# A change to a kernel

A Trainium2 kernel in raw Bass. Each change is traced through the code before it is run; then its result is given, and at the end why.

## The inputs

From the reference program:

~~~python
kernel_name = 'mk_prb_d4_jaxref_r8_6cdce6'
~~~

The reference program's inputs, by name, type and shape:

~~~text
L0_attn_x: float32 [2, 512, 256]
L0_attn_q_kernel: float32 [256, 256]
L0_attn_k_kernel: float32 [256, 64]
L0_attn_v_kernel: float32 [256, 64]
L0_attn_out_kernel: float32 [256, 256]
L0_ffn_router_w: float32 [256, 8]
L0_ffn_w1: float32 [8, 256, 512]
L0_ffn_v1: float32 [8, 256, 512]
L0_ffn_w2: float32 [8, 512, 256]
L1_attn_wq: float32 [256, 256]
L1_attn_bq: float32 [256]
L1_attn_wk: float32 [256, 256]
L1_attn_bk: float32 [256]
L1_attn_wv: float32 [256, 256]
L1_attn_bv: float32 [256]
L1_attn_wo: float32 [256, 256]
L1_attn_bo: float32 [256]
L1_ffn_SU_ug: float32 [256]
L1_ffn_SU_dp: float32 [1024]
L1_ffn_Wscale_ug: float32 [2048]
L1_ffn_Wscale_dp: float32 [256]
L1_ffn_W_up: float32 [1024, 256]
L1_ffn_W_gate: float32 [1024, 256]
L1_ffn_W_down: float32 [256, 1024]
L2_attn_Wq: float32 [256, 256]
L2_attn_bq: float32 [256]
L2_attn_Wk: float32 [256, 256]
L2_attn_bk: float32 [256]
L2_attn_Wv: float32 [256, 256]
L2_attn_bv: float32 [256]
L2_attn_Wo: float32 [256, 256]
L2_attn_bo: float32 [256]
L2_ffn_Wg: float32 [8, 256]
L2_ffn_W1: float32 [8, 128, 256]
L2_ffn_W2: float32 [8, 256, 128]
L2_ffn_W3: float32 [8, 128, 256]
L2_ffn_bias: float32 [8]
L3_attn_W_qkvz: float32 [256, 12288]
L3_attn_W_ba: float32 [256, 64]
L3_attn_conv_kernel: float32 [4, 1, 8192]
L3_attn_A_log: float32 [32]
L3_attn_dt_bias: float32 [32]
L3_attn_norm_weight: float32 [128]
L3_attn_W_out: float32 [4096, 256]
L3_ffn_lut: float32 [16]
L3_ffn_gate_idx: int32 [688, 256]
L3_ffn_up_idx: int32 [688, 256]
L3_ffn_down_idx: int32 [256, 688]
~~~

## The kernel

This version passes the check below. Parts that the changes do not touch are left out, as marked.

~~~python
from contextlib import ExitStack
import numpy as np
import concourse.bass as bass
from concourse import mybir
F32 = mybir.dt.float32
I32 = mybir.dt.int32
U32 = mybir.dt.uint32
ALU = mybir.AluOpType
ACT = mybir.ActivationFunctionType
AX = mybir.AxisListType
P = 128
B, T, C = 2, 512, 256
N = B * T
KC = C // P
TT = N // P
NH, HD = 16, 16
HP = 32
HG = P // HP
NG = NH // HG
# ... lines 20 to 37 left out
    def buf(self, name, shape, dtype=F32):
        return self.ctx.enter_context(self.nc.sbuf_tensor(f"{self.name}_{name}", shape, dtype))
# ... lines 40 to 42 left out
def layer_norm(nc, name, ps, x, xn, mean_of, ident, ahead=None):
    with Stage(nc, name) as s:
        square = s.buf("square", [P, KC, N])
# ... lines 46 to 48 left out
        var_ready, std_ready, rstd_ready, spread, normed = (
            s.sem("var_ready"), s.sem("std_ready"), s.sem("rstd_ready"), s.sem("spread"), s.sem("normed"))
        eps_ready = s.sem("eps_ready")
        ST = T // P
        with nc.Block() as block:
# ... lines 54 to 59 left out
            def _(pe):
# ... lines 61 to 72 left out
                for b in range(B):
                    pe.wait_ge(rstd_ready, b + 1)
                    for q in range(ST):
                        tt = b * ST + q
# ... lines 77 to 80 left out
            def _(dve):
# ... lines 82 to 92 left out
                for b in range(B):
                    dve.wait_ge(spread, b + 1)
                    dve.wait_ge(squared, KC * (b + 1))
                    for k in range(KC):
                        part = slice(b * T, (b + 1) * T)
                        dve.tensor_tensor(xn[:, k, part], xn[:, k, part], ps[:, 2 * B + b, :],
                                          ALU.mult).then_inc(normed, 1)
# ... lines 100 to 118 left out
    def __init__(self, s, d, weights, first, entries, buf=None):
        self.weights, self.first, self.d = weights, first, d
        buf = buf or s.buf
# ... lines 122 to 137 left out
        part = slice(q * LOOKED // 4, (q + 1) * LOOKED // 4)
# ... lines 139 to 144 left out
class Routing:
# ... lines 146 to 159 left out
        self.pick, self.part = s.buf("pick", [P, TOP, TT, E_ALL]), s.buf("part", [P, TOP, TT, E_ALL])
# ... lines 161 to 202 left out
        for tt in range(TT):
# ... lines 204 to 207 left out
    def turn_rows(self, pe, ps, bank, xn, ident, p):
        if p >= 2:
            pe.wait_ge(self.row_ready, p - 1)
        for tt in (2 * p, 2 * p + 1):
            for k in range(KC):
                at = tt % 2 * C + k * P
# ... lines 214 to 229 left out
    def take_rows(self, act, ps, bank, p):
        act.wait_ge(self.rows_psum, p + 1)
        of = ps[:, bank, :].rearrange("p (t c) -> p t c", c=C)
        act.activation(self.row[:, :, 2 * p:2 * p + 2, 0:C], of.unsqueeze(1).broadcast_to([P, TOP, 2, C]),
                       ACT.Copy).then_inc(self.row_ready, 1)
# ... lines 235 to 246 left out
        for tt in range(TT):
# ... lines 248 to 250 left out
        for tt in range(TT):
# ... lines 252 to 321 left out
    def scatter(self, pool, tt):
# ... lines 323 to 327 left out
        for k in range(TOP):
            pool.indirect_dma_start(self.rows, bass.IndirectOffsetOnAxis(self.slots[:, k, tt:tt + 1], 0),
                                    self.row[:, k, tt, :], None).then_inc(self.scattered, 16)
# ... lines 331 to 334 left out
def rope_and_experts(nc, whole, ps, d, x, xn, ident, looked_up):
    with Stage(nc, "a0") as s:
        route = Routing(nc, s, whole, d, "f0", False)
        rows = route.rows
        FF = 512
        FT = FF // P
# ... lines 341 to 343 left out
        def at(name, shape, kb, dtype=F32):
# ... lines 345 to 347 left out
        rope, square = at("rope", [P, 2, T], 8), at("square", [P, 4, T], 12)
# ... lines 349 to 361 left out
        gated, gt = at("gated", [P, 2, FF], 139.5), at("gt", [P, 2, FT, P], 143.5)
# ... lines 363 to 387 left out
        ST = T // P
# ... lines 389 to 411 left out
        with nc.Block() as block:
            @block.sync
            def _(sp):
# ... lines 415 to 425 left out
                PARTS = ((0, "f0_w1", KC), (KC * FF, "f0_w3", KC), (2 * KC * FF, "f0_w2", FT))
                def load_part(e, j):
                    first, name, parts = PARTS[j]
# ... lines 429 to 645 left out
            def _(act):
# ... lines 647 to 652 left out
                for t in range(NT):
                    kind, b, g = tile(t)
                    act.wait_ge(proj_ready, t + 1)
                    act.activation(qk[:, b * NG + g, kind, :], ps[:, t % 3, :], ACT.Copy).then_inc(raw_ready, 1)
                    if t >= NG and g == 0:
                        act.wait_ge(summed, t // NG)
                    act.activation(square[:, g, :], ps[:, t % 3, :], ACT.Square).then_inc(sq_ready, 1)
# ... lines 660 to 672 left out
                def take_x(i):
# ... lines 674 to 676 left out
                    act.activation(xt[:, i % 2, :, :].rearrange("p k t -> p (k t)"),
                                   ps[:, XT, 0:C], ACT.Copy).then_inc(xt_ready, 1)
                def silu(i):
                    act.wait_ge(h_psum, i + 1)
                    if i >= 2:
                        act.wait_ge(gated_ready, i - 1)
                    act.activation(act_h[:, i % 2, :], ps[:, H1 + i % 2, :], ACT.Silu).then_inc(silu_ready, 1)
                def take_gated(i):
# ... lines 685 to 687 left out
                    act.activation(gt[:, i % 2, :, :].rearrange("p f t -> p (f t)"), ps[:, GT, :],
                                   ACT.Copy).then_inc(gt_ready, 1)
# ... lines 690 to 706 left out
            def _(pool):
                def add_squares(r):
                    pool.wait_ge(sq_ready, NG * r + 2)
                    pool.tensor_tensor(square[:, 0, :], square[:, 0, :], square[:, 1, :], ALU.add).then_inc(half_summed, 1)
                    pool.wait_ge(sq_ready, NG * r + 4)
                    pool.tensor_tensor(square[:, 2, :], square[:, 2, :], square[:, 3, :], ALU.add).then_inc(half_summed, 1)
# ... lines 713 to 715 left out
                    pool.tensor_tensor(squares[:, :], square[:, 0, :], square[:, 2, :], ALU.add).then_inc(summed, 1)
# ... lines 717 to 733 left out
                for tt in range(TT):
                    pool.wait_ge(probs_used, HG * (4 + 3 * tt))
# ... lines 736 to 744 left out
            def _(dve):
# ... lines 746 to 751 left out
                for b in range(B):
                    for g in range(NG):
                        first = (b * NG + g) * ST
                        of = ps[:, V_BANK, b * 256:(b + 1) * 256].rearrange("p (s g e) -> p s g e", s=ST, g=NG)
                        cp = dve.tensor_copy(values[:, first:first + ST, 0:HD], of[:, :, g, :])
                cp.then_inc(values_ready, 1)
# ... lines 758 to 799 left out
                def add_out(b, m):
                    dve.wait_ge(out_ready, b * KC + m + 1)
                    part = x[:, m, b * T:(b + 1) * T]
                    dve.tensor_tensor(part, part, ps[:, OUT_BANK[b * KC + m], :], ALU.add).then_inc(added, 1)
# ... lines 804 to 832 left out
def alibi_attention(nc, ps, d, x, xn, norm, then):
    with Stage(nc, "a1") as s:
# ... lines 835 to 874 left out
        ST = T // P
        UNITS = 2 * ST
        NI = B * NG
        ALL_UNITS = NI * UNITS
        SETS, RING = 3, 6
        Q_BANK, K_BANK = 6, 7
        TOP_ROW = HD + 2
# ... lines 882 to 885 left out
        with nc.Block() as block:
# ... lines 887 to 892 left out
            def _(pe):
# ... lines 894 to 911 left out
                def project_v(t):
# ... lines 913 to 915 left out
                    for half in range(2):
                        tt = 2 * t + half
# ... lines 918 to 1022 left out
            def _(act):
# ... lines 1024 to 1031 left out
                def take_top(i):
# ... lines 1033 to 1035 left out
                    act.activation(top_rows[:, i % 2, :], ps[:, Q_BANK, :], ACT.Copy).then_inc(top_taken, 1)
                def take_v(t):
# ... lines 1038 to 1040 left out
                    act.activation(values[:, 2 * t:2 * t + 2, :, 0:HD],
                                   ps[:, K_BANK, :].rearrange("p (t h e) -> p t h e", t=2, h=NH),
                                   ACT.Copy).then_inc(v_taken, 1)
# ... lines 1044 to 1055 left out
                def copy_mixed(i):
# ... lines 1057 to 1059 left out
                    act.activation(mixed[:, i % 2, :], ps[:, Q_BANK + i % 2, :], ACT.Copy).then_inc(mixed_ready, 1)
# ... lines 1061 to 1104 left out
            def _(dve):
# ... lines 1106 to 1108 left out
                def row_top(n):
# ... lines 1110 to 1113 left out
                    at = 2 * half * HP + TOP_ROW
# ... lines 1115 to 1128 left out
                for n in range(ALL_UNITS):
                    i, kt, half = pair(n)
                    dve.wait_ge(score_psum, n + 1)
                    at = ps[:, banks(ALL_UNITS + n), 0:P]
# ... lines 1133 to 1148 left out
def linear_and_experts(nc, whole, ps, d, x, xn, ident, norm, rows):
    with Stage(nc, "a2") as s:
# ... lines 1151 to 1153 left out
        FF = 128
# ... lines 1155 to 1168 left out
        XS, DEEP = 6, 3
        xs, xt = s.buf("xs", [P, XS, ROW]), s.buf("xt", [P, DEEP, KC, P])
        act_h, gated, gt = s.buf("act_h", [P, 2, FF]), s.buf("gated", [P, DEEP, FF]), s.buf("gt", [P, DEEP, P])
# ... lines 1172 to 1187 left out
        RING, ROW_BANK, ROUTE_BANK = 5, 5, 7
# ... lines 1189 to 1193 left out
        with nc.Block() as block:
# ... lines 1195 to 1217 left out
            def _(pe):
# ... lines 1219 to 1263 left out
                def turn_gated(i):
# ... lines 1265 to 1269 left out
                    pe.transpose(ps[:, GT[i % 2], 0:P], gated[:, i % DEEP, :], ident[:, :]).then_inc(gt_psum, 1)
# ... lines 1271 to 1300 left out
                def turn_sums(b):
                    for m in range(KC):
                        for q in range(TT // B):
                            tt = b * TT // B + q
                            pe.wait_ge(both_added, tt // 2 + 1)
# ... lines 1306 to 1313 left out
            def _(act):
# ... lines 1315 to 1319 left out
                for t in range(NT):
                    kind, m, b = tile(t)
                    act.wait_ge(proj_ready, t + 1)
                    at = ps[:, t % RING, :]
# ... lines 1324 to 1327 left out
                    act.activation(expo[:, n, :], at, ACT.Exp, bias=bias[:, kind, m:m + 1]).then_inc(exp_ready, 1)
                    act.activation(relu[:, n, :], at, ACT.Relu, bias=bias[:, kind, m:m + 1]).then_inc(relu_ready, 1)
                    n += 1
                def take_x(i):
# ... lines 1332 to 1334 left out
                    act.activation(xt[:, i % DEEP, :, :].rearrange("p k t -> p (k t)"), ps[:, XT[i % 2], 0:C],
                                   ACT.Copy).then_inc(xt_ready, 1)
                def silu(i):
                    act.wait_ge(h_psum, i + 1)
                    if i >= 2:
                        act.wait_ge(gated_ready, i - 1)
                    act.activation(act_h[:, i % 2, :], ps[:, H[i % 2], 0:FF], ACT.Silu).then_inc(silu_ready, 1)
# ... lines 1342 to 1357 left out
            def _(pool):
# ... lines 1359 to 1362 left out
                for tt in range(TT):
                    for k in range(TOP):
                        pool.indirect_dma_start(got[:, k, tt, :], None, y_dram, bass.IndirectOffsetOnAxis(
                            route.slots[:, k, tt:tt + 1], 0)).then_inc(got_loaded[tt // 2], 16)
# ... lines 1367 to 1431 left out
class HadamardWeights:
    INTER = 1024
    def __init__(self, s, d):
        FT = self.INTER // P
# ... lines 1436 to 1446 left out
        for to, of in ((self.su_ug, "f1_su_ug"), (self.had, "hadamard"), (self.su_dp, "f1_su_dp"),
                       (self.sc_up, "f1_sc_up"), (self.sc_gate, "f1_sc_gate"), (self.sc_dp, "f1_sc_dp")):
            sp.dma_start(to[:, :], d[of]).then_inc(self.small, 16)
        sp.dma_start(self.raw[:, :, :], d["f1_w_down"].rearrange("(f p) n -> p f n", p=P)).then_inc(self.down_loaded, 16)
        for to, of in ((self.gate, "f1_w_gate"), (self.up, "f1_w_up")):
# ... lines 1452 to 1454 left out
        for n, (of, to) in enumerate(((self.raw, self.mid), (self.mid, self.raw), (self.raw, self.mid))):
# ... lines 1456 to 1462 left out
def hadamard_layer(nc, s, ps, d, x, xn, looked_up, weights):
    INTER = 1024
    FT = INTER // P
# ... lines 1466 to 1472 left out
    act_h, gated = s.buf("act_h", [P, 2, T]), s.buf("gated", [P, 4, T])
# ... lines 1474 to 1480 left out
    with nc.Block() as block:
# ... lines 1482 to 1522 left out
        def _(act):
            for q in range(4):
                act.wait_ge(w_psum, q + 1)
                act.activation(w_down[:, 2 * q:2 * q + 2, :].rearrange("p f n -> p (f n)"), ps[:, 4 + q, :],
                               ACT.Copy, scale=1.0 / 32).then_inc(w_ready, 1)
# ... lines 1528 to 1537 left out
        def _(dve):
# ... lines 1539 to 1548 left out
            for t in range(TILES):
# ... lines 1550 to 1553 left out
                dve.scalar_tensor_tensor(gated[:, t % 4, :], ps[:, 2 + t % 2, :], sc_both[:, f:f + 1],
# ... lines 1555 to 1563 left out
KH, VPK = 16, 2
VH = KH * VPK
TAPS = 4
CH = T // P
PR = B * VPK
def delta_and_looked_up(nc, ps, d, x, xn, norm, looked_up):
    K_G, K_NBETA, K_BETA, K_NEG, K_LEFT, K_END, K_GC = range(7)
# ... lines 1571 to 1576 stand in the diff
    NB = P // SB
    Q4 = [slice(k * HP, (k + 1) * HP) for k in range(4)]
    FIRST, SECOND = slice(0, P // 2), slice(P // 2, P)
# ... lines 1580 to 1583 left out
    with Stage(nc, "a3") as s:
# ... lines 1585 to 1622 left out
        zs = s.buf("zs", [P, 2, TT, VPK * P])
        low, decay, grown = (s.buf(n, [P, PR, P]) for n in ("low", "decay", "grown"))
        gc_turned, gc_rows = s.buf("gc_turned", [P, 2, P]), s.buf("gc_rows", [P, 2, PR, P])
        v0, v0_off = s.buf("v0", [P, 3, PR, P]), s.buf("v0_off", [P, 3, PR, HP])
# ... lines 1627 to 1635 stand in the diff
        act_h = [of[:, :, :].rearrange("p r t -> p (r t)") for of in (sq, out_t)]
        f_gated = [of[:, :, :].rearrange("p r t -> p (r t)") for of in (xf, xnorm, state, rest)]
# ... lines 1638 to 1643 left out
        (filled_raw, cleared) = sems("filled_raw", "cleared")
# ... lines 1645 to 1658 left out
        (zh_ready, th_ready, wc_psum, wc_ready, c_psum, inv_ready) = sems(
            "zh_ready", "th_ready", "wc_psum", "wc_ready", "c_psum", "inv_ready")
        (ks_psum, rest_ready, x_psum, vnew_ready, o_psum, ds_psum, state_ready) = sems(
            "ks_psum", "rest_ready", "x_psum", "vnew_ready", "o_psum", "ds_psum", "state_ready")
        (xf_ready, sq_ready, var_ready, rstd_ready, xnorm_ready, ot_psum, ot_ready, y_psum, added) = sems(
# ... lines 1664 to 1669 left out
        BG, BK, BT, BO, BW, BZ, BH, BR = range(8)
# ... lines 1671 to 1678 left out
        def bank(n):
            return ps[:, n, :].rearrange("p (r t) -> p r t", r=PR)
        def narrow(n):
            return ps[:, n, 0:PR * HP].rearrange("p (r t) -> p r t", r=PR)
        def upper(n):
            return ps[:, n, PR * P // 2:].rearrange("p (r t) -> p r t", r=PR)
        def lower(n):
            return ps[:, n, 0:PR * P // 2].rearrange("p (r t) -> p r t", r=PR)
        def gate(kind, w, r):
            tt, vh = r // VPK * CH + w % CH, w // CH * VPK + r % VPK
# ... lines 1689 to 1691 left out
        def made(w):
            return 0 <= w < W
# ... lines 1694 to 1708 left out
        with nc.Block() as block:
            @block.sync
            def _(sp):
# ... lines 1712 to 1719 left out
                def spread(w):
                    sp.wait_ge(v0_ready, PR * (w + 1))
                    sp.dma_start(v_dram[w % 2, 0:P * PR * P].rearrange("(p r c) -> p r c", p=P, r=PR),
                                 v0[:, w % 3, :, :]).then_inc(v0_stored, 16)
                    if w >= 1:
                        sp.wait_ge(off_loaded, 64 * w)
                    for k in range(4):
                        of = slice(k * HP, k * HP + SB)
                        sp.dma_start(v0_off[of, w % 3, :, SB:],
                                     v0[of, w % 3, :, k * HP + SB:(k + 1) * HP]).then_inc(off_loaded, 16)
# ... lines 1730 to 1756 left out
                for w in range(-2, W):
# ... lines 1758 to 1763 left out
                        load_qkv(sp, h + 2)
# ... lines 1765 to 1771 stand in the diff
                        load_gates(w + 3)
# ... lines 1773 to 1776 left out
                for c in range(CH):
                    sp.wait_ge(added, W - CH + c + 1)
# ... lines 1779 to 1784 left out
            def _(pe):
# ... lines 1786 to 1793 left out
                def project_z(g, n, to):
# ... lines 1795 to 1801 stand in the diff
                                           start=k == 0, stop=k == KC - 1)
                    mm.then_inc(z_ready, 1)
                def part(w, n):
                    parts = parts_of(w)
                    if n >= len(parts):
                        return
                    if n % 2 == 0:
                        at = bg_parts.index(parts[n])
                        if at:
                            wait_part(pe, bg_parts[at - 1])
                    elif n == 1:
                        pe.wait_ge(v0_ready, PR * (w + 3))
                        pe.wait_ge(at_ready, w + 3)
                    else:
                        wait_part(pe, parts[n - 2])
                    g, t = parts[n]
                    if t < 8:
                        project(g, t, (BG, BK)[n % 2])
                    else:
                        project_z(g, t - 8, (BG, BK)[n % 2])
# ... lines 1822 to 1848 left out
                def join_a(w):
# ... lines 1850 to 1853 left out
                    for r in range(PR):
                        for q in Q4:
                            mm = pe.matmul(narrow(BW)[q, r, :], v0_off[q, w % 3, r, :], t_wide[q, 1, r, :],
                                           start=True, stop=True)
                    mm.then_inc(wa_psum, 1)
# ... lines 1859 to 1865 stand in the diff
                            pe.matmul(bank(BZ)[q, r, q], wa[q, r, :], t_wide[q, 0, r, :], start=True, stop=True)
                    for r in range(PR):
                        for k in range(3):
                            q, at_col = Q4[k], Q4[k % 2]
                            mm = pe.matmul(lower(BH)[q, r, at_col], t_wide[q, 0, r, :], wa[q, r, :],
                                           start=True, stop=True)
                    mm.then_inc(a_psum, 1)
                def join_b(w):
                    pe.wait_ge(tb_ready, w + 1)
                    for r in range(PR):
                        for k in (0, 2):
                            mm = pe.matmul(narrow(BW)[Q4[k + 1], r, :], v0[Q4[k], w % 3, r, Q4[k + 1]],
                                           tb[Q4[k], r, :], start=True, stop=True)
                    mm.then_inc(wb_psum, 1)
                def close_b(w):
                    pe.wait_ge(wb_ready, w + 1)
                    pe.wait_ge(za_ready, w + 1)
                    for r in range(PR):
                        for k in (0, 2):
                            pe.matmul(bank(BZ)[Q4[k], r, Q4[k + 1]], wb[Q4[k + 1], r, :], za[Q4[k + 1], r, :],
                                      start=True, stop=True)
# ... lines 1887 to 1905 stand in the diff
                    if w % CH == 0:
                        return
                    pe.wait_ge(state_ready, PR * grown_before(w))
                    for b in range(B):
                        mm = pe.matmul(bank(BR)[:, VPK * b:VPK * (b + 1), :], chunk(w, 1, b),
                                       state[:, VPK * b:VPK * (b + 1), :], start=True, stop=True)
                    mm.then_inc(ks_psum, 1)
                def solve(w):
                    if w % CH == 0:
                        pe.wait_ge(vrow_ready, w + 1)
                    else:
                        pe.wait_ge(rest_ready, PR * grown_before(w))
                    pe.wait_ge(inv_ready, w + 1)
                    for r in range(PR):
                        right = v_row[:, w % 4, r, :] if w % CH == 0 else rest[:, r, :]
                        mm = pe.matmul(bank(BR)[:, r, :], inv[:, w % 2, r, :], right, start=True, stop=True)
                    mm.then_inc(x_psum, 1)
                def ask(w):
                    if w >= 2:
                        pe.wait_ge(added, w - 1)
                    if w % CH == 0:
                        return
# ... lines 1928 to 1939 stand in the diff
                    if w % CH == CH - 1:
                        return
                    pe.wait_ge(vnew_ready, PR * (w + 1))
                    for r in range(PR):
                        mm = pe.matmul(bank(BR)[:, r, :], k_row[:, w % 4, r, :], v_new[:, r, :],
                                       start=True, stop=True)
                    mm.then_inc(ds_psum, 1)
                def turn_out(w):
                    if (w + 1) % CH == CH - 1:
                        pe.wait_ge(vnew_ready, PR * (w + 2))
                    elif w + 1 < W:
                        pe.wait_ge(state_ready, PR * grown_before(w + 2))
                    pe.wait_ge(xnorm_ready, w + 1)
                    for r in range(PR):
                        mm = pe.transpose(bank(BR)[:, r, :], xnorm[:, r, :], ident[:, :])
                    mm.then_inc(ot_psum, 1)
                def project_out(w):
                    if w % CH == 0:
                        pe.wait_ge(wo_loaded, 16 * (w // CH + 1))
                    pe.wait_ge(ot_ready, w + 1)
                    if w >= 1:
                        pe.wait_ge(added, w)
                    if w + 1 < W:
                        pe.wait_ge(xf_ready, w + 2)
                    for m in range(KC):
                        for v in range(VPK):
                            mm = pe.matmul(bank(BO)[:, B * m:B * (m + 1), :], w_out[:, v, m * P:(m + 1) * P],
                                           out_t[:, v::VPK, :], start=v == 0, stop=v == VPK - 1)
                    mm.then_inc(y_psum, 1)
# ... lines 1969 to 2054 left out
                for t in range(WF, F_TILES):
                    f_raise(t)
                    if t > WF:
# ... lines 2058 to 2100 stand in the diff
                    mt, b = order(g)[t // B], t % B
                    act.wait_ge(proj_ready, 8 * g + t + 1)
                    if g >= 1:
                        act.wait_ge(conv_ready, 4 * g - 3 + t // B if g >= 2 else 4)
# ... lines 2105 to 2111 stand in the diff
                    act.wait_ge(conv_ready, 4 * g + i + 1)
                    act.activation(qkv[:, g % 2, mt, :, :], qkv[:, g % 2, mt, :, :], ACT.Silu).then_inc(qkv_ready, 1)
                def part(w, n):
                    parts = parts_of(w)
                    if n < len(parts):
                        g, t = parts[n]
                        if t < 8:
                            copy_raw(g, t, (BG, BK)[n % 2])
                        else:
                            silu_z(g, t - 8, (BG, BK)[n % 2])
# ... lines 2122 to 2129 left out
                def make_values(w):
                    act.wait_ge(vrow_psum, w + 1)
                    act.activation(v_row[:, w % 4, :, :], bank(BT), ACT.Copy).then_inc(vrow_ready, 1)
                def make_keys(w):
                    act.wait_ge(krow_psum, w + 1)
                    for r in range(PR):
                        act.activation(k_row[:, w % 4, r, :], bank(BT)[:, r // VPK, :], ACT.Copy,
                                       scale=gate(K_LEFT, w, r)).then_inc(krow_ready, 1)
                def copy_tb(w):
                    act.wait_ge(a_psum, w + 1)
                    act.activation(tb[0:3 * HP, :, :], lower(BH)[0:3 * HP, :, 0:HP], ACT.Copy).then_inc(tb_ready, 1)
                def copy_wb(w):
                    act.wait_ge(wb_psum, w + 1)
# ... lines 2143 to 2155 stand in the diff
                        act.activation(v_new[:, r, :], bank(BR)[:, r, :], ACT.Copy,
                                       scale=gate(K_BETA, w, r)).then_inc(vnew_ready, 1)
                def square(w):
                    act.wait_ge(xf_ready, w + 1)
                    if w >= 1:
                        act.wait_ge(var_ready, w)
                    for r in range(PR):
                        act.activation(sq[:, r, :], xf[:, r, :], ACT.Square,
                                       accum_out=sums[:, r:r + 1]).then_inc(sq_ready, 1)
                def copy_out(w):
                    act.wait_ge(ot_psum, w + 1)
                    if w >= 1:
                        act.wait_ge(y_psum, w)
                    act.activation(out_t[:, :, :], bank(BR), ACT.Copy, scale=nw[:, 0:1]).then_inc(ot_ready, 1)
# ... lines 2170 to 2194 left out
                silu(0, 1)
# ... lines 2196 to 2200 left out
                silu(0, 2)
                f_silu(2)
                silu(0, 3)
# ... lines 2204 to 2216 left out
                for n in range(4):
# ... lines 2218 to 2230 stand in the diff
                    if made(w + 2):
                        make_values(w + 2)
                    if silus:
                        silu(w // CH + 1, 0)
# ... lines 2235 to 2257 stand in the diff
            @block.gpsimd
            def _(pool):
# ... lines 2260 to 2262 left out
                def root(w):
                    pool.wait_ge(var_ready, w + 1)
                    if w >= 1:
                        pool.wait_ge(xnorm_ready, w)
                    pool.tensor_tensor(rstd[:, :], var[:, :], half[:, :], ALU.pow).then_inc(rstd_ready, 1)
                def normed(w):
                    pool.wait_ge(rstd_ready, w + 1)
                    if w >= 1:
                        pool.wait_ge(ot_psum, w)
                    pool.tensor_tensor(xnorm[:, :, :], xf[:, :, :],
                                       rstd[:, :].unsqueeze(2).broadcast_to([P, PR, P]), ALU.mult
                                       ).then_inc(xnorm_ready, 1)
                def substitute(w):
# ... lines 2276 to 2292 left out
                                           ALU.add).then_inc(sub_step, 1)
# ... lines 2294 to 2305 stand in the diff
                    mt = order(g)[i]
# ... lines 2307 to 2329 left out
                def make_at(w):
# ... lines 2331 to 2337 stand in the diff
                    dve.wait_ge(kq_ready, w + 1)
                    dve.wait_ge(decay_ready, w + 1)
                    for r in range(PR):
                        dve.scalar_tensor_tensor(v0[:, w % 3, r, :], bank(BK)[:, 2 * (r // VPK) + 1, :], gate(K_NBETA, w, r),
                                                 decay[:, r, :], ALU.mult, ALU.mult).then_inc(v0_ready, 1)
# ... lines 2343 to 2349 stand in the diff
                def widen(w):
# ... lines 2351 to 2356 left out
                def close_wa(w):
                    dve.wait_ge(wa_psum, w + 1)
                    dve.tensor_tensor(wa[:, :, :], narrow(BW), ident32[:, :].unsqueeze(1).broadcast_to([P, PR, HP]),
                                      ALU.add).then_inc(wa_ready, 1)
                def copy_za(w):
                    dve.wait_ge(a_psum, w + 1)
# ... lines 2363 to 2371 stand in the diff
                    dve.wait_ge(ks_psum, grown_before(w))
                    dve.wait_ge(vrow_ready, w + 1)
                    for r in range(PR):
                        dve.scalar_tensor_tensor(rest[:, r, :], bank(BR)[:, r, :], gate(K_NEG, w, r),
                                                 v_row[:, w % 4, r, :], ALU.mult, ALU.add).then_inc(rest_ready, 1)
                def gated(w):
                    dve.wait_ge(o_psum, w + 1)
                    if w % CH == 0:
                        dve.wait_ge(zs_ready, 4 * (w // CH) + 4)
                    if w >= 1:
                        dve.wait_ge(sq_ready, PR * w)
                        dve.wait_ge(xnorm_ready, w)
                    dve.scalar_tensor_tensor(xf[:, :, :].rearrange("p (b v) t -> p b (v t)", b=B),
                                             bank(BO).rearrange("p (b v) t -> p b (v t)", b=B), float(P) ** -0.5,
                                             zs[:, w // CH % 2, w % CH::CH, :], ALU.mult, ALU.mult).then_inc(xf_ready, 1)
                def carry(w):
                    if w % CH == CH - 1:
                        return
                    dve.wait_ge(ds_psum, grown_before(w + 1))
                    if w % CH == 0:
                        dve.tensor_copy(state[:, :, :], bank(BR)).then_inc(state_ready, PR)
                        return
                    for r in range(PR):
                        dve.scalar_tensor_tensor(state[:, r, :], state[:, r, :], gate(K_END, w, r),
                                                 bank(BR)[:, r, :], ALU.mult, ALU.add).then_inc(state_ready, 1)
                def reduce(w):
                    dve.wait_ge(sq_ready, PR * (w + 1))
                    if w >= 1:
                        dve.wait_ge(rstd_ready, w)
                    dve.tensor_scalar(var[:, :], sums[:, :], 1.0 / P, 1e-6, ALU.mult, ALU.add).then_inc(var_ready, 1)
                def add_out(w):
                    dve.wait_ge(y_psum, w + 1)
                    c = w % CH
                    part = x[:, :, :].rearrange("p m (b t) -> p m b t", b=B)[:, :, :, c * P:(c + 1) * P]
                    dve.tensor_tensor(part, part, ps[:, BO, :].rearrange("p (m b t) -> p m b t", m=KC, b=B),
                                      ALU.add).then_inc(added, 1)
# ... lines 2408 to 2420 left out
                def kind(k):
# ... lines 2422 to 2428 stand in the diff
                dve.tensor_tensor(z_a[:, :, :], ba[:, :, VH:], dt_bias[:, :].unsqueeze(1).broadcast_to([P, TT, VH]),
# ... lines 2430 to 2487 left out
                dve.wait_ge(gated_ready, F_TILES)
# ... lines 2489 to 2500 stand in the diff
                        widen(w)
# ... lines 2502 to 2505 left out
                    if made(w + 2):
# ... lines 2507 to 2531 stand in the diff
    out[:, :, :HD] = np.repeat(w.reshape(k, -1, HD), copies, axis=1)
# ... lines 2533 to 2539 left out
def _constants():
# ... lines 2541 to 2543 left out
    inv = (f(1.0) / (f(10000.0) ** frac)).astype(f)
    ang = np.arange(T, dtype=f)[:, None] * inv[None, :]
# ... lines 2546 to 2638 left out
        ps = s.ctx.enter_context(nc.psum_tensor("ps", [P, 8, BANK], F32))
# ... lines 2640 to 2673 left out
~~~

## The check

Each version is built for the chip and then run in the instruction-level simulator with its race detector on. The run must end, and the outputs must be finite and agree with the reference within bounds. A version can fail by a data race, a semaphore race, a deadlock, NaN or inf, wrong values, a read of memory that it has not written, or a refusal by the build. The simulator fills memory that was never written with NaN and refuses most reads of bytes that still belong to an earlier tile. The race detector takes semaphore waits and drains, with what follows from them, as order. Queue order serves between TensorE's matmuls and transposes, except in the row-tile case below; on another engine it does not order a compute instruction's write after an earlier compute instruction's read, whatever the distance. It also counts as data races, when nothing orders them, two engines on one PSUM bank and 32-partition quadrant, reads included; two matmuls from different row tiles of one tiling mode into one bank and quadrant; and two Pool instructions in which different Q7 cores both read or both write the same 16 partitions, the cores being counted from each operand's start partition. A wait on an engine's compute instruction covers its earlier compute instructions. Most reads of SBUF or PSUM bytes last written under another tensor's name are refused, padding included.

## Change 1, to the kernel above

~~~diff
--- before.py
+++ after.py
@@ -1571,6 +1571,7 @@
     KINDS = 7
     ORDER = (0, 2, 3, 1)
     FIRST_ORDER = (1, 0, 2, 3)
+    Z_ORDER = (0, 2, 1, 3)
     F_TILES = WF * B
     W = CH * KH
     SB = 16
@@ -1627,9 +1628,10 @@
         l16, z16, term = s.buf("l16", [HP, 2, SB * SB]), s.buf("z16", [HP, 2, 2, SB * SB]), s.buf("term", [HP, SB, SB])
         t_narrow, t_wide = s.buf("t_narrow", [P, 2, PR, SB]), s.buf("t_wide", [P, 2, PR, HP])
         wa, wb, za, tb = (s.buf(n, [P, PR, HP]) for n in ("wa", "wb", "za", "tb"))
-        wc, z_half, t_half = (s.buf(n, [P, PR, P // 2]) for n in ("wc", "z_half", "t_half"))
+        corner = s.buf("corner", [P, PR, P // 2])
         inv = s.buf("inv", [P, 2, PR, P])
-        at, qg, v_row, k_row = (s.buf(n, [P, 4, PR, P]) for n in ("at", "qg", "v_row", "k_row"))
+        at, qg = (s.buf(n, [P, 5, PR, P]) for n in ("at", "qg"))
+        v_row, k_row = (s.buf(n, [P, 4, PR, P]) for n in ("v_row", "k_row"))
         state, rest, v_new = (s.buf(n, [P, PR, P]) for n in ("state", "rest", "v_new"))
         xf, sq, xnorm, out_t = (s.buf(n, [P, PR, P]) for n in ("xf", "sq", "xnorm", "out_t"))
         sums, var, rstd = s.buf("sums", [P, PR]), s.buf("var", [P, PR]), s.buf("rstd", [P, PR])
@@ -1765,7 +1767,7 @@
                     if c == 2 and 2 <= h + 2 < KH:
                         sp.wait_ge(z_ready, 4 * (h + 2))
                         load_z(sp, h + 2)
-                    if c == 2 and h >= 1:
+                    if c == 3 and 1 <= h:
                         sp.wait_ge(y_psum, CH * h)
                         load_out(sp, h)
                     if made(w + 3):
@@ -1795,7 +1797,7 @@
                     if n == 0:
                         pe.wait_ge(wz_loaded, 16 * g + 16)
                     for i in range(2):
-                        tt = 2 * n + i
+                        tt = 2 * Z_ORDER[n] + i
                         for k in range(KC):
                             mm = pe.matmul(ps[:, to, i * 256:(i + 1) * 256],
                                            xn[:, k, tt * P:(tt + 1) * P], w_z[:, k, :],
@@ -1859,7 +1861,7 @@
                 def close_a(w):
                     pe.wait_ge(wa_ready, w + 1)
                     if w >= 1:
-                        pe.wait_ge(inv_ready, w)
+                        pe.wait_ge(zh_ready, w)
                         pe.wait_ge(th_ready, w)
                     for r in range(PR):
                         for q in Q4:
@@ -1887,19 +1889,25 @@
                         mm = pe.matmul(lower(BH)[Q4[1], r, Q4[0]], za[Q4[1], r, :], wb[Q4[1], r, :],
                                        start=True, stop=True)
                     mm.then_inc(b_psum, 1)
-                def join_c(w):
-                    pe.wait_ge(th_ready, w + 1)
+                def join_and_close_c(w):
+                    if made(w):
+                        pe.wait_ge(th_ready, w + 1)
+                    if made(w - 1):
+                        pe.wait_ge(wc_ready, w)
+                        pe.wait_ge(zh_ready, w)
+                    if made(w - 2):
+                        pe.wait_ge(inv_ready, w - 1)
                     for r in range(PR):
-                        mm = pe.matmul(upper(BW)[SECOND, r, :], v0[FIRST, w % 3, r, SECOND], t_half[FIRST, r, :],
-                                       start=True, stop=True)
-                    mm.then_inc(wc_psum, 1)
-                def close_c(w):
-                    pe.wait_ge(wc_ready, w + 1)
-                    pe.wait_ge(zh_ready, w + 1)
-                    for r in range(PR):
-                        mm = pe.matmul(bank(BZ)[FIRST, r, SECOND], wc[SECOND, r, :], z_half[SECOND, r, :],
-                                       start=True, stop=True)
-                    mm.then_inc(c_psum, 1)
+                        if made(w):
+                            begun = pe.matmul(upper(BW)[SECOND, r, :], v0[FIRST, w % 3, r, SECOND],
+                                              corner[FIRST, r, :], start=True, stop=True)
+                        if made(w - 1):
+                            closed = pe.matmul(upper(BW)[FIRST, r, :], corner[SECOND, r, :],
+                                               inv[SECOND, (w - 1) % 2, r, SECOND], start=True, stop=True)
+                    if made(w):
+                        begun.then_inc(wc_psum, 1)
+                    if made(w - 1):
+                        closed.then_inc(c_psum, 1)
                 def recall(w):
                     if w >= 2:
                         pe.wait_ge(ot_ready, w - 1)
@@ -1928,12 +1936,12 @@
                     pe.wait_ge(state_ready, PR * grown_before(w))
                     pe.wait_ge(qg_ready, w + 1)
                     for r in range(PR):
-                        pe.matmul(bank(BO)[:, r, :], qg[:, w % 4, r, :], state[:, r, :], start=r == 0, stop=False)
+                        pe.matmul(bank(BO)[:, r, :], qg[:, w % 5, r, :], state[:, r, :], start=r == 0, stop=False)
                 def answer(w):
                     pe.wait_ge(vnew_ready, PR * (w + 1))
                     pe.wait_ge(at_ready, w + 1)
                     for r in range(PR):
-                        mm = pe.matmul(bank(BO)[:, r, :], at[:, w % 4, r, :], v_new[:, r, :],
+                        mm = pe.matmul(bank(BO)[:, r, :], at[:, w % 5, r, :], v_new[:, r, :],
                                        start=w % CH == 0 and r == 0, stop=r == PR - 1)
                     mm.then_inc(o_psum, 1)
                 def grow_state(w):
@@ -2058,43 +2066,43 @@
                         f_lower(t - 1)
                 f_lower(F_TILES - 1)
                 pe.wait_ge(cleared, 2)
-                for w in range(W + 2):
-                    if made(w - 1):
-                        recall(w - 1)
+                for w in range(W + 3):
+                    if made(w - 2):
+                        recall(w - 2)
                     if made(w + 2):
                         make_scores(w + 2)
-                    if made(w - 1):
-                        ask(w - 1)
+                    if made(w - 2):
+                        ask(w - 2)
                     if made(w + 2):
                         turn_values(w + 2)
-                    if made(w - 1):
-                        solve(w - 1)
+                    if made(w - 2):
+                        solve(w - 2)
+                    if w == W:
+                        join_and_close_c(w)
                     part(w, 0)
                     if made(w):
                         join_a(w)
-                    if made(w - 1):
-                        grow_state(w - 1)
+                    if made(w - 2):
+                        grow_state(w - 2)
                     if made(w):
                         close_a(w)
-                    if made(w - 1):
-                        answer(w - 1)
+                    if made(w - 2):
+                        answer(w - 2)
                     if made(w):
                         join_b(w)
                     part(w, 1)
                     if made(w):
                         close_b(w)
-                    if made(w - 2):
-                        turn_out(w - 2)
+                    if made(w - 3):
+                        turn_out(w - 3)
                     part(w, 2)
                     if made(w + 2):
                         turn_keys(w + 2)
                     if made(w):
-                        join_c(w)
-                    if made(w - 2):
-                        project_out(w - 2)
+                        join_and_close_c(w)
+                    if made(w - 3):
+                        project_out(w - 3)
                     part(w, 3)
-                    if made(w):
-                        close_c(w)
             @block.scalar
             def _(act):
                 def copy_raw(g, t, of):
@@ -2105,7 +2113,10 @@
                     act.activation(raw[:, mt, b, TAPS - 1:], ps[:, of, :], ACT.Copy).then_inc(raw_ready, 1)
                 def silu_z(g, n, of):
                     act.wait_ge(z_ready, 4 * g + n + 1)
-                    act.activation(zs[:, g % 2, 2 * n:2 * n + 2, :].rearrange("p t n -> p (t n)"),
+                    if g >= 2 and n >= 2:
+                        act.wait_ge(xf_ready, CH * (g - 1))
+                    first = 2 * Z_ORDER[n]
+                    act.activation(zs[:, g % 2, first:first + 2, :].rearrange("p t n -> p (t n)"),
                                    ps[:, of, :], ACT.Silu).then_inc(zs_ready, 1)
                 def silu(g, i):
                     mt = order(g)[i]
@@ -2143,13 +2154,16 @@
                     act.activation(wb[:, :, :], narrow(BW), ACT.Copy).then_inc(wb_ready, 1)
                 def copy_half(w):
                     act.wait_ge(b_psum, w + 1)
-                    act.activation(t_half[FIRST, :, :], lower(BH)[FIRST, :, :], ACT.Copy).then_inc(th_ready, 1)
+                    act.activation(corner[FIRST, :, :], lower(BH)[FIRST, :, :], ACT.Copy).then_inc(th_ready, 1)
                 def copy_wc(w):
                     act.wait_ge(wc_psum, w + 1)
-                    act.activation(wc[SECOND, :, :], upper(BW)[SECOND, :, :], ACT.Copy).then_inc(wc_ready, 1)
-                def copy_whole(w):
+                    if w >= 1:
+                        act.wait_ge(c_psum, w)
+                    act.activation(corner[SECOND, :, :], upper(BW)[SECOND, :, :], ACT.Copy).then_inc(wc_ready, 1)
+                def copy_closed(w):
                     act.wait_ge(c_psum, w + 1)
-                    act.activation(inv[:, w % 2, :, :], bank(BZ), ACT.Copy).then_inc(inv_ready, 1)
+                    act.activation(inv[FIRST, w % 2, :, SECOND], upper(BW)[FIRST, :, :],
+                                   ACT.Copy).then_inc(inv_ready, 1)
                 def new_values(w):
                     act.wait_ge(x_psum, w + 1)
                     for r in range(PR):
@@ -2218,13 +2232,13 @@
                     silu_z(0, n, PROJ[n % 3])
                 for t in range(WF, F_TILES):
                     f_silu(t)
-                for w in range(W + 2):
+                for w in range(W + 3):
                     silus = parts_of(w) if w % CH == 1 else []
                     if made(w + 2):
                         make_decay(w + 2)
                         grow(w + 2)
-                    if made(w - 1):
-                        new_values(w - 1)
+                    if made(w - 2):
+                        new_values(w - 2)
                     part(w, 0)
                     if made(w):
                         copy_tb(w)
@@ -2235,23 +2249,25 @@
                     if made(w):
                         copy_wb(w)
                     part(w, 1)
+                    if w == W:
+                        copy_closed(w - 1)
                     if made(w):
                         copy_half(w)
+                    if made(w - 3):
+                        copy_out(w - 3)
                     if made(w - 2):
-                        copy_out(w - 2)
-                    if made(w - 1):
-                        square(w - 1)
+                        square(w - 2)
                     if silus:
                         silu(w // CH + 1, 1)
+                    part(w, 2)
+                    if silus:
+                        silu(w // CH + 1, 2)
                     if made(w):
                         copy_wc(w)
-                    if silus:
-                        silu(w // CH + 1, 2)
-                    part(w, 2)
+                    if made(w) and made(w - 1):
+                        copy_closed(w - 1)
                     if silus:
                         silu(w // CH + 1, 3)
-                    if made(w):
-                        copy_whole(w)
                     part(w, 3)
                     if made(w + 2):
                         make_keys(w + 2)
@@ -2294,12 +2310,12 @@
                     pool.wait_ge(sub_step, steps * (w + 1))
                     pool.tensor_copy(z16[:, w % 2, 1, :].rearrange("p (i c) -> p i c", i=SB),
                                      z16[:, w % 2, 0, :].rearrange("p (c i) -> p i c", c=SB)).then_inc(sub_done, 1)
-                for w in range(-2, W + 1):
+                for w in range(-2, W + 2):
                     if made(w + 2):
                         substitute(w + 2)
-                    if made(w - 1):
-                        root(w - 1)
-                        normed(w - 1)
+                    if made(w - 2):
+                        root(w - 2)
+                        normed(w - 2)
             @block.vector
             def _(dve):
                 def convolve(g, i, j):
@@ -2331,7 +2347,7 @@
                     dve.wait_ge(kq_ready, w + 1)
                     dve.wait_ge(decay_ready, w + 1)
                     dve.tensor_tensor(
-                        at[:, w % 4, :, :].rearrange("p (b v) t -> p b v t", b=B),
+                        at[:, w % 5, :, :].rearrange("p (b v) t -> p b v t", b=B),
                         bank(BK)[:, 0::2, :].unsqueeze(2).broadcast_to([P, B, VPK, P]),
                         decay[:, :, :].rearrange("p (b v) t -> p b v t", b=B), ALU.mult).then_inc(at_ready, 1)
                 def make_v0(w):
@@ -2343,7 +2359,7 @@
                 def make_qg(w):
                     dve.wait_ge(grown_ready, w + 1)
                     dve.tensor_tensor(
-                        qg[:, w % 4, :, :].rearrange("p (b v) t -> p b v t", b=B),
+                        qg[:, w % 5, :, :].rearrange("p (b v) t -> p b v t", b=B),
                         qkv[:, w // CH % 2, 0, :, w % CH * P:(w % CH + 1) * P].unsqueeze(2).broadcast_to(
                             [P, B, VPK, P]),
                         grown[:, :, :].rearrange("p (b v) t -> p b v t", b=B), ALU.mult).then_inc(qg_ready, 1)
@@ -2363,9 +2379,13 @@
                     for k in (1, 3):
                         cp = dve.tensor_copy(za[Q4[k], :, :], bank(BZ)[Q4[k], :, Q4[k]])
                     cp.then_inc(za_ready, 1)
-                def copy_z_half(w):
+                def copy_halves(w):
                     dve.wait_ge(b_psum, w + 1)
-                    dve.tensor_copy(z_half[SECOND, :, :], bank(BZ)[SECOND, :, SECOND]).then_inc(zh_ready, 1)
+                    if w >= 2:
+                        dve.wait_ge(x_psum, w - 1)
+                    for of in (SECOND, FIRST):
+                        cp = dve.tensor_copy(inv[of, w % 2, :, of], bank(BZ)[of, :, of])
+                    cp.then_inc(zh_ready, 1)
                 def make_right(w):
                     if w % CH == 0:
                         return
@@ -2422,7 +2442,8 @@
                     return gates[:, k * TT:(k + 1) * TT, :]
                 dve.memset(raw[:, :, :, 0:TAPS - 1], 0.0).then_inc(filled_raw, 1)
                 dve.memset(v0_off[:, :, :, :], 0.0).then_inc(filled_raw, 1)
-                dve.wait_ge(filled_raw, 2)
+                dve.memset(inv[SECOND, :, :, FIRST], 0.0).then_inc(filled_raw, 1)
+                dve.wait_ge(filled_raw, 3)
                 dve.wait_ge(small, SMALL * 16)
                 dve.wait_ge(ba_ready, 1)
                 ba = ps[:, 0, :].rearrange("p (t n) -> p t n", t=TT)
@@ -2489,12 +2510,12 @@
                 for n in (BZ, BH):
                     dve.memset(ps[:, n, :], 0.0).then_inc(cleared, 1)
                 f_add(1)
-                for w in range(W + 2):
+                for w in range(W + 3):
                     late = w % CH == 2
                     if made(w + 2):
                         make_low(w + 2)
-                    if made(w - 1):
-                        make_right(w - 1)
+                    if made(w - 2):
+                        make_right(w - 2)
                     if made(w + 2):
                         make_v0(w + 2)
                     if made(w):
@@ -2507,25 +2528,25 @@
                         make_qg(w + 2)
                     if made(w):
                         copy_za(w)
-                    if made(w - 1):
-                        carry(w - 1)
-                        gated(w - 1)
+                    if made(w - 2):
+                        carry(w - 2)
+                        gated(w - 2)
                     conv(w, 0)
                     if late:
                         conv(w, 1)
                         conv(w, 2)
                     if made(w):
-                        copy_z_half(w)
+                        copy_halves(w)
                     if not late:
                         conv(w, 1)
                         conv(w, 2)
                         conv(w, 3)
-                    if made(w - 1):
-                        reduce(w - 1)
+                    if made(w - 2):
+                        reduce(w - 2)
                     if late:
                         conv(w, 3)
-                    if made(w - 2):
-                        add_out(w - 2)
+                    if made(w - 3):
+                        add_out(w - 3)
 def _heads_padded(w, copies=1):
     k = w.shape[0]
     out = np.zeros((k, w.shape[1] // HD * copies, HP), np.float32)
~~~

### Trace

1. The hunks, in order.
 - `Z_ORDER` is new.
 - Buffers: `wc`, `z_half`, `t_half` become `corner`. `at` and `qg` go to 5 slots; `v_row` and `k_row` stay at 4.
 - SP: `load_out` moves to c == 3.
 - `project_z` and `silu_z`: token tiles follow `Z_ORDER`; a wait on `xf_ready` is added.
 - `close_a` waits `zh_ready` instead of `inv_ready`.
 - `join_c` and `close_c` merge; the close now targets upper(BW)[FIRST].
 - `ask` and `answer` use slot % 5.
 - The PE, ACT, Pool and DVE loops delay the state chain by one trip, to w-2 and w-3.
 - ACT: `copy_half` and `copy_wc` write `corner`; `copy_closed` writes one block of `inv`; `part(w, 2)` and `silu 2` move earlier.
 - DVE: `copy_halves` fills `inv`'s diagonal blocks; a memset fills its lower block; `filled_raw` rises to 3.

2. Values in `inv`. Formerly all of BZ was copied. Now [FIRST, FIRST] and [SECOND, SECOND] come from BZ through `copy_halves`, [FIRST, SECOND] from `copy_closed`, and [SECOND, FIRST] from the memset. BZ was zeroed and `close_a` and `close_b` address only the diagonal halves, so the zero block agrees. The closing product is corner[SECOND].T times inv[SECOND, SECOND], the former wc.T times z_half. Both matmuls have K = 64, M = 64 and 64 columns, and `upper` is 64 wide, so shapes agree.

3. Is every block there before `solve` reads it? `solve(w)` waits `inv_ready` w+1, set by `copy_closed(w)` after `c_psum` w+1. The closing matmul waited `zh_ready` w+1, which follows `copy_halves(w)` and the earlier DVE memset. All four blocks are ordered.

4. Reuse of `inv`'s two slots. `copy_halves(w)` waits `x_psum` w-1, hence `solve(w-2)`, the last reader of that slot. The close of w-2 also reads the slot, but it was issued in trip w-1, ahead of `solve(w-2)` in trip w, and the wait covers earlier PE work. `copy_closed(w-1)` follows `c_psum` w, behind `solve(w-3)`.

5. `corner`. `copy_half(w)` waits `b_psum` w+1, and `close_b(w)` comes after the join of w-1 that read FIRST. `copy_wc(w)` waits `c_psum` w, so the close of w-1 has read SECOND. Both halves are written before being read.

6. Bank BW inside the merged routine. The join uses rows 0-63 into partitions 64-127, the close rows 64-127 into partitions 0-63. Different row tiles share a bank but never a quadrant; the Trainium skill's PSUM page gives the collision per bank and quadrant. `th_ready` w+1 covers `copy_wb(w)`; `inv_ready` w-1 covers `copy_closed(w-2)`; `wc_ready` w covers `copy_wc(w-1)`.

7. The removed `close_c(w)` used to wait `wc_ready` w+1 before `join_a(w+1)` rewrote BW. What orders this now? In trip w+1, `solve(w-1)` precedes `join_a(w+1)` and waits `inv_ready` w. `copy_closed(w-1)` stands after `copy_wc(w)` on ACT, so that wait covers both readers. Trip 1 is different: `solve(-1)` is not made. There `turn_values(3)` comes first and rewrites BT, which `make_keys(2)` reads at the end of ACT's trip 0, after `copy_wc(0)`. The wait on those keys, or one in `join_a`, stands in left-out lines. BT's reuse requires such a wait, but it cannot be quoted.

8. BZ and BH. `close_a(w)` waits `zh_ready` w and `th_ready` w. `copy_halves` is now BZ's last reader, so dropping `inv_ready` loses nothing; with `inv_ready` w it would have waited on a copy of the same trip.

9. The end, with W = 64. Trip 63 makes join 63 and close 62. Trip 64 calls the routine because w == W: it waits `wc_ready` 64, `zh_ready` 64 and `inv_ready` 63, all from trip 63. ACT's `copy_closed(63)` runs in trip 64, so `solve(63)` in trip 65 finds `inv_ready` 64. `turn_out(63)`, `copy_out(63)`, `project_out(63)` and `add_out(63)` run in trip 66, inside range(W + 3). Pool reaches trip 65 and roots 63.

10. Slots of `at` and `qg`. Trip w writes number w+2, whose slot was last used by w-3. `make_at(w+2)` waits `kq_ready` w+3; `make_scores(w+2)` follows `answer(w-3)` and `ask(w-3)` of trip w-1 on PE. `make_qg(w+2)` comes later on DVE, and writes only SBUF.

11. `v_row` kept 4 slots: `make_values(w+2)` overwrites number w-2, which is used in the same trip. Is it too early? `turn_values(w+2)` precedes `solve(w-2)` on PE, so `vrow_psum` alone would not suffice. ACT, however, runs `new_values(w-2)` first, with `act.wait_ge(x_psum, w + 1)` for that number. This covers `solve(w-2)` and, through `rest_ready`, `make_right(w-2)`. For `k_row`, `grow_state(w-2)` precedes `turn_keys(w+2)` on PE, and `krow_psum` carries it.

12. `zs`. `gated` takes tiles c and c+4. `Z_ORDER` gives n = 0, 1 tiles 0, 1, 4, 5 and n = 2, 3 the others. For n >= 2 the wait is `xf_ready` 4(g-1), that is `gated(4g-5)`, which runs in trip 4g-3. It cannot be met from ACT's trip 4g-4. `parts_of` is left out. The silus and `load_z` at c == 2 fit z parts ending in trip 4g-3. There `gated` needs only `answer(w-2)` and earlier work, which PE reaches before `join_b`, so ACT waiting in a part of that trip closes no cycle. Tiles for n < 2 rest on `square`'s earlier `xf_ready` waits, given parts in trip 4g-4 or later.

13. `recall(w-2)` reads the keys of `qkv` one trip later than before. Head g-2's last recall, number 4g-5, is in trip 4g-3. `ORDER` puts mt 1, the keys, last, and `conv` follows `gated(w-2)` on DVE, whose `o_psum` wait covers that recall if the key convolution starts in trip 4g-3. The body of `conv` is left out.

14. `load_out(h)` at w = 4h+3 waits `y_psum` 4h, reached by `project_out(4h-1)` in PE's trip 4h+2; `project_out(4h)` in trip 4h+3 needs it. For h = 15 that is w = 63, inside SP's range.

15. BR, BO, `state`, `xf` and `sums` shift together, with relative order unchanged. ACT's moved `part(w, 2)` waits a projection PE issues before the merged routine. SBUF: three 1 KiB buffers become one and two 2 KiB slots are added, net +2 KiB; the total cannot be formed.

16. No printed line shows a fault. The riskiest new access is `join_a`'s rewrite of BW after the displaced `copy_wc`; `solve`'s `inv_ready` wait closes it from trip 2, with trip 1 depending on left-out lines. Remaining doubt lies in `parts_of` and `conv`. The forecast is a pass.

Verdict before the run: it passes the check (chance of passing: 80 in 100).

### Result

The version failed with a data race.

~~~text
PsumBankConflict: PSUM bank conflict (core 0): PE WRITE(ps) and the earlier DVE READ(ps) both use PSUM bank 3, partitions 0-31, and nothing orders them: the earlier instruction is DVE instruction #831 and engine PE is only synchronized with DVE instructions through #830.
Prior Instruction I-27641 : DVE TensorScalarPtr wait:S[a3_zs_ready]>=4 out=[dt.float32@a3_xf_set:[[512, 128], [1, 512]]] in=[dt.float32@ps_set+1536:[[4096, 128], [1, 512]], 0.08838834764831845, dt.float32@a3_zs_set:[[4096, 128], [1024, 2], [1, 256]]] op0=AluOpType.mult reverse0=False op1=AluOpType.mult reverse1=False apply_transpose=False is_tensor_scalar_addr=False is_scalar_tensor_tensor=True is_tensor_tensor_scan=False negate_second_output=False  update:S[a3_xf_ready]++1
Current Instruction I-10955 :  PE Matmult wait:S[a3_qg_ready]>=2 out=[dt.float32@ps_set+1536:[[4096, 128], [1, 128]]] in=[dt.float32@a3_state_set:[[512, 128], [1, 128]], dt.float32@a3_qg_set+512:[[2560, 128], [1, 128]]] start_tensor_calc=True stop_tensor_calc=False tile_size=(128, 128) tile_position=(0, 0) 
~~~

## Trying a fix

The PE matmul, with `qg_ready` at 2 and `qg` offset 512, is `ask(1)` starting in BO, bank 3. The unfinished DVE read is `gated(0)`. PE is synchronized only through #830: `state_ready` covers `carry(0)`, which precedes `gated(0)`. From number 2 on, `added` w-1 implies `project_out(w-2)`, which waited `xf_ready` w. Number 1 has no such predecessor. Formerly `gated(0)` and then `copy_z_half(1)` ran in trip 1, and `close_c(1)` waited `zh_ready` 2 before `ask(1)` in trip 2. Now `gated(0)` runs in trip 2, while that trip's merged routine waits only `zh_ready` 2, from trip 1. The merged close dropped the cover. `ask(1)` needs `xf_ready` 1 directly; restoring the current `zh_ready` wait would undo the deferred close. The other printed BO and BR writers have their own waits.

~~~diff
--- before.py
+++ after.py
@@ -1930,4 +1930,6 @@
                     mm.then_inc(x_psum, 1)
                 def ask(w):
+                    if w == 1:
+                        pe.wait_ge(xf_ready, 1)
                     if w >= 2:
                         pe.wait_ge(added, w - 1)
~~~

`gated(0)` increments `xf_ready` to 1, so the wait orders its BO read before `ask(1)`. It needs `answer(0)` and the first z tiles, all ahead of trip 3 on PE, so no cycle forms. Later numbers keep their chain through `added`. No count or space changes. The remaining risk is a second fault behind this one: a key convolution against the later `recall`, or another access in left-out lines that leaned on the removed waits. Chance of passing: 77 in 100.

The patched version passed the check.

The pass confirms that `xf_ready` 1 orders `gated(0)` before `ask(1)`; the patched version was not run on a chip. The wait cures the fault and keeps the later trips. Two statements in the try are false. Trip 2's routine does not wait "only `zh_ready` 2": it also waits `th_ready` 3, `wc_ready` 2 and `inv_ready` 1. Waiting `zh_ready` w+1 there would not "undo the deferred close", which would still serve w-1.

## Why change 1 failed

The rule that decides the case is the check's: two engines on one PSUM bank and quadrant need an order between them, a read included.

Before the change a second wait covered the same read. `close_c(1)` also waited `wc_ready` 2, and on ACT `copy_wc(1)` stood behind `square(0)`, which waits `xf_ready` 1. After the change `wc_ready` 2 is raised in trip 1, ahead of `square(0)`. The routine's `th_ready` 3 does not help either: `copy_half(2)` stands before `square(0)` in ACT's trip 2. `close_a(3)` waits `zh_ready` 3 only after `ask(1)`.

By the Trainium skill's PSUM page hardware does not arbitrate such a pair: an overlap on a chip raises `PSUM_COLLISION` and can corrupt the read. Whether the streams overlap there is not run.

The trace in hindsight. Step 15 went wrong. It dismissed `BO` with "`state`, `xf` and `sums` shift together, with relative order unchanged", and so never ran `ask(1)` against `gated(0)`. Unchanged relative order within the chain says nothing of waits borrowed from the part that did not shift.

Step 7 began listing what the removed `close_c` had waited for, but followed `wc_ready` w+1 only as protection of BW, not through `square`'s `xf_ready` wait ahead of `copy_wc` on ACT, and left out its companion `pe.wait_ge(zh_ready, w + 1)`. Step 8 looked at `zh_ready` only as protection of BZ.

The printed code showed a gap in `ask`'s own waits. `ask` skips its `added` wait below w = 2, and `project_out(0)`, the first call with an `xf_ready` w+2 wait, serves `ask(2)`. Running the first two trips of the `BO` chain by hand would likely have exposed it. Step 16's "No printed line shows a fault" was therefore too sure, and `join_a`'s rewrite of BW was not the riskiest access.

To carry over. When a pipeline stage is delayed by a trip and a wait is removed or lowered by one, list every earlier instruction on the signalling engine that the old wait covered, and what the waits of those instructions covered on other engines. Then recheck each PSUM bank's first reuse, where the guards for later trips do not yet exist.
